# A change to a kernel

A Trainium2 kernel in raw Bass. Each change is traced through the code before it is run; then its result is given, and at the end why.

## The inputs

From the reference program:

~~~python
kernel_name = 'mk_adj_preln_d4_adj_r2_29eb0b'
~~~

The reference program's inputs, by name, type and shape:

~~~text
x: float32 [16, 512, 128]
adj: float32 [512, 512]
L0_gnn_Wg0: float32 [128, 128]
L0_gnn_bg0: float32 [128]
L0_gnn_Wg1: float32 [128, 128]
L0_gnn_bg1: float32 [128]
L0_gnn_Wih: float32 [4, 512, 128]
L0_gnn_Whh: float32 [4, 512, 128]
L0_gnn_bih: float32 [4, 512]
L0_gnn_bhh: float32 [4, 512]
L1_gnn_W: float32 [128, 128]
L1_gnn_a: float32 [256, 1]
L2_gnn_W1: float32 [256, 128]
L2_gnn_b1: float32 [256]
L2_gnn_g1: float32 [256]
L2_gnn_be1: float32 [256]
L2_gnn_W2: float32 [128, 256]
L2_gnn_b2: float32 [128]
L2_gnn_g2: float32 [128]
L2_gnn_be2: float32 [128]
L3_gnn_Wqkv: float32 [128, 384]
L3_gnn_Wo: float32 [128, 128]
~~~

## The kernel

This version passes the check below. Parts that the changes do not touch are left out, as marked.

~~~python
from contextlib import ExitStack
import concourse.bass as bass
from concourse import mybir
F32 = mybir.dt.float32
F32R = mybir.dt.float32r
ALU = mybir.AluOpType
ACT = mybir.ActivationFunctionType
P = 128
NB, T, D = 16, 512, 128
CH = T // P
SKIP = 4
HALVES = 2
MIX = 4
EPS = 1e-5
NEG = -1e30
SLOPE = 0.2
VECS = [("bih", 16), ("bg0", 1), ("b1", 2), ("g1", 2), ("be1", 2), ("b2", 1), ("g2", 1), ("be2", 1), ("a", 2)]
COL, _at = {}, 0
for _name, _n in VECS:
    COL[_name] = _at
    _at += _n
NVEC = _at
BHH_COL = 32
class Step:
    def __init__(self, j, slot, i=None, unroll=0):
        self.j, self.slot, self.i, self.unroll = j, slot, i, unroll
    def has(self, lag):
        return not isinstance(self.j, int) or 0 <= self.j - lag < NB
    def b(self, lag):
        return self.j - lag
    def ring(self, lag, n):
        return (self.slot - lag) % n
    def group(self, lag):
        at = (self.slot - lag) // MIX
        return at if self.i is None else self.i * (self.unroll // MIX) + at
    def member(self, lag):
        return (self.slot - lag) % MIX
    def from_(self, lag, n):
        return not isinstance(self.j, int) or self.j - lag >= n
def pipeline(eng, start, unroll, lags, step, between=lambda j: None, first=0):
    for j in range(first, start):
        step(Step(j, j))
        between(j)
    with eng.Fori(0, (NB - start) // unroll) as i:
        for k in range(unroll):
            step(Step(i * unroll + (start + k), start + k, i, unroll))
    for j in range(NB, NB + lags):
        step(Step(j, j))
        between(j)
def program(nc, x, adj, Wg0, bg0, Wg1, bg1, Wih, Whh, bih, bhh, gat_W, gat_a,
            W1, b1, g1, be1, W2, b2, g2, be2, Wqkv, Wo, out):
    ctx = ExitStack()
    with ctx:
        def sb(name, shape, dt=F32):
            return ctx.enter_context(nc.sbuf_tensor(name, shape, dt))
        def sem(name):
            return ctx.enter_context(nc.semaphore(name))
        bank = [ctx.enter_context(nc.psum_tensor(f"bank{i}", [P, 512], F32)) for i in range(8)]
        X = sb("x_stream", [P, NB, CH, D])
        A = sb("adj_rows", [P, CH, T])
        Ath = sb("adjT_hi", [P, CH, T], F32R)
        Atl = sb("adjT_lo", [P, CH, T], F32R)
        with nc.sbuf_tensor("col_hi", [P, NB, T], F32R) as Ch, nc.sbuf_tensor("col_lo", [P, NB, T], F32R) as Cl:
            pass
        ZK = sb("z_kept", [P, HALVES, NB, T])
# ... lines 66 to 69 left out
        V = sb("vec_cols", [P, 48])
# ... lines 71 to 111 left out
        SR = sb("scratch_r", [P, 8192], F32R)
        SF = sb("scratch_f", [P, 9728])
        Chm, Clm = (t.rearrange("p (n e) t -> p n (e t)", e=MIX).rearrange("p n (t e) -> p n t e", e=MIX)
                    for t in (Ch, Cl))
        def mixed(t, st, lag):
            return t[:, bass.ds(st.group(lag), 1), :, st.member(lag)].rearrange("p o t -> p (o t)")
# ... lines 118 to 137 left out
        N = carve(SF, 0, 4, CH, D)
# ... lines 139 to 155 left out
        TG = carve(SF, 0, 2, 4, T)
        CC = carve(SF, 4096, 2, T)
        TC = carve(SF, 5120, 2, T)
        HF = carve(SF, 6144, 2, T)
        TA = carve(SF, 7168, T)
        TB = carve(SF, 7680, T)
        HT = carve(SF, 9216, T)
        AG = carve(SF, 2560, T)
        U = carve(SF, 3072, 2, CH, T)
        PT = carve(SF, 7168, CH, T)
        NT = carve(SF, 2048, T)
# ... lines 167 to 169 left out
        RZ = carve(SF, 2048, 2, HALVES, T)
# ... lines 171 to 188 left out
        def apart(dve):
            pads.append(len(pads) % 32)
            dve.memset(pad[0:1, pads[-1]:pads[-1] + 1], 0.0)
        def ln_stats(dve, st, lag, nth):
            b, r = st.b(lag), st.ring(lag, 2)
            n = nth * NB + b
            if nth or st.from_(lag, 2):
                dve.wait_ge(ln_sums, n - 1)
            apart(dve)
            for c in range(CH):
                i = dve.bn_stats(stats[:, r, c, :], X[:, bass.ds(b, 1), c, :].rearrange("p o d -> p (o d)"))
            i.then_inc(ln_stats_done, 1)
# ... lines 201 to 224 left out
        def ln_apply(act, st, lag, nth, ring):
            b, r = st.b(lag), st.ring(lag, 2)
            n = nth * NB + b
            act.wait_ge(ln_scale_ready, n + 1)
            for c in range(CH):
                i = act.activation(N[:, st.ring(lag, ring), c, :],
                                   X[:, bass.ds(b, 1), c, :].rearrange("p o d -> p (o d)"),
                                   ACT.Relu, bias=nbias[:, r, c:c + 1], scale=rstd[:, r, c:c + 1])
            i.then_inc(ln_normed, 1)
        def product(pe, o, w, xv, first=True, last=True):
            pe.matmul(o, w[0], xv[0], start=first, stop=False)
            pe.matmul(o, w[0], xv[1], start=False, stop=False)
            return pe.matmul(o, w[1], xv[0], start=False, stop=last)
        def colb(t, b):
            return t[:, bass.ds(b, 1), :].rearrange("p o t -> p (o t)")
        def z_kept(h, b):
            return colb(ZK[:, h], b)
        def o_kept(b):
            return colb(ZK[:, 0], b)
# ... lines 244 to 249 left out
        ahat_tmp = sem("ahat_tmp")
        gate_mm = sem("gate_mm")
        cell_gates = sem("cell_gates")
        all_gates = sem("all_gates")
        cell_parts = sem("cell_parts")
        cell_new = sem("cell_new")
        cell_tanh = sem("cell_tanh")
        h_full, h_hi, h_split = sem("h_full"), sem("h_hi"), sem("h_split")
        def attention_events(name, events):
            return {k: sem(f"{name}_{k}") for k in events.split()}
        gat = attention_events("gat", "col t1 x_new t2 nt proj s1 s1_8 u e_top l_top bias relu v exp pt_mm pt_dve "
                               "pt_act ag_mm ag out_mm rden final")
        att = attention_events("att", "col t1 x_new t2 nt_hi nt w_hi w_split proj qt_hi qt sc u bias exp pt_mm "
                               "pt_dve pt_act ag_mm ag out_mm rden final")
        l2_hi, l2_split = sem("l2_h_hi"), sem("l2_h_split")
        l2_agg, l2_agg_hi, l2_agg_split = sem("l2_agg"), sem("l2_agg_hi"), sem("l2_agg_split")
        l2_z, l2_zkept, l2_zstats = sem("l2_z"), sem("l2_z_kept"), sem("l2_z_stats")
        bn_var, bn_rs, bn_ready = sem("bn_var"), sem("bn_rs"), sem("bn_ready")
        l2_relu = sem("l2_relu")
        l2_o, l2_o_stats, l2_kept = sem("l2_o"), sem("l2_o_stats"), sem("l2_o_kept")
        causal_ready, mask_ready = sem("causal_ready"), sem("mask_ready")
        out_dma = sem("out_dma")
        block = ctx.enter_context(nc.Block())
        GATES = (0, 2, 1, 3)
        def lstm_units(p):
            nb = {1: 1, 2: 2, 3: 2, 4: 4}[p]
            return nb, T // p, NB // (2 * nb)
        SUB, GAT0 = {1: 0}, {1: 0}
        for _p in range(1, SKIP + 1):
            _r = lstm_units(_p)[2]
            SUB[_p + 1] = SUB[_p] + _r * _p * 2
            GAT0[_p + 1] = GAT0[_p] + _r * 2 * (4 * _p - 1)
        def col_view(t, p, r, k, s):
            nb, nw, _ = lstm_units(p)
            n = nw * nb // MIX
            if p == 1:
                return t.rearrange("q g t e -> q (g t e)")[:, bass.ds(r * (2 * T) + k * T, T)]
            at, group = (0, r * 2 + k) if nb == MIX else (k * n, r)
            v = t[:, bass.ds(group, 1), at * p:(at + n) * p, :]
            return v.rearrange("q o (w s) e -> q (o w) s e", s=p)[:, :, s, :]
        def tile_view(v, p):
            nb, nw, _ = lstm_units(p)
            v = v[:, 0:nb * nw]
            return v if p == 1 else v.rearrange("q (w e) -> q w e", e=MIX)
        def lstm_loop(eng, body):
            for p in range(1, SKIP + 1):
                R_ = lstm_units(p)[2]
                after = (p + 1, 0) if 1 < p < SKIP else None
                body(p, 0, (p, 1) if p > 1 else None)
                if R_ > 2:
                    with eng.Fori(1, R_ - 1) as r:
                        body(p, r, (p, r + 1) if p > 1 else None)
                body(p, R_ - 1, after)
        def begun(p, r):
            return p > 2 or (p == 2 and not (isinstance(r, int) and r == 0))
        GROUPS = [("adj", 0), ("adj", 1), ("adj", 2), ("adj", 3), ("vec", 0), ("bg1", 0), ("rowsum", 0),
                  ("colsum", 0), ("diag", 0), ("deg", 0), ("tw", 0), ("dinv", 0), ("bnw", 0), ("fold", 0),
                  ("wih", 0), ("wih", 1), ("wih", 2), ("wih", 3), ("whh", 0), ("whh", 1), ("whh", 2),
                  ("ahat", 0), ("ahat", 1), ("ahat", 2), ("ahat", 3)]
        BANKS = [3, 4, 5, 6, 7, 7, 7] + [7] * 7 + [0, 1, 2, 3] + [1, 5, 7] + [4, 5, 6, 7]
        BEFORE_GCN, INPUT_WEIGHTS, STATE_WEIGHTS, A_HAT = range(0, 4), range(14, 18), range(18, 21), range(21, 25)
        WITH_GCN = {2: range(4, 7), 3: range(7, 8), 4: range(8, 9), 5: range(9, 11), 7: range(11, 14),
                    NB + 3: INPUT_WEIGHTS}
        L2_EARLY = {NB: range(0, 1), NB + 1: range(1, 2), NB + 2: range(2, 4), NB + 3: range(4, 6)}
        @block.sync
        def _(sp):
            xv = x.rearrange("b (c p) d -> p b c d", p=P)
            sp.dma_start(X[:, 0, :, :], xv[:, 0, :, :]).then_inc(in_x0, 16)
            sp.dma_start(A[:, :, :], adj.rearrange("(c p) s -> p c s", p=P)).then_inc(in_adj, 16)
            sp.dma_start(gcn_w32[:, 0, :], Wg0).then_inc(in_gcn_w, 16)
            sp.dma_start(gcn_w32[:, 1, :], Wg1).then_inc(in_gcn_w, 16)
            for q in range(4):
                for b in range(max(4 * q, 1), 4 * q + 4):
                    sp.dma_start(X[:, b, :, :], xv[:, b, :, :]).then_inc(in_x[q], 16)
                if q == 0:
                    r = 0
                    for ap, n in ((bih.rearrange("l (g d) -> (l g) d", d=P), 16), (bg0.rearrange("(o d) -> o d", o=1), 1),
                                  (b1.rearrange("(o d) -> o d", o=2), 2), (g1.rearrange("(o d) -> o d", o=2), 2),
                                  (be1.rearrange("(o d) -> o d", o=2), 2), (b2.rearrange("(o d) -> o d", o=1), 1),
                                  (g2.rearrange("(o d) -> o d", o=1), 1), (be2.rearrange("(o d) -> o d", o=1), 1),
                                  (gat_a.rearrange("(k o) u -> k (o u)", k=2), 2)):
                        sp.dma_start(vec_rows[r:r + n, :], ap).then_inc(in_vec, 16)
                        r += n
                    sp.dma_start(bhh_rows[0:16, :], bhh.rearrange("l (g d) -> (l g) d", d=P)).then_inc(in_vec, 16)
                    sp.dma_start(bg1_row[:, :], bg1.rearrange("(o d) -> o d", o=1)).then_inc(in_vec, 16)
                if q == 0:
                    sp.dma_start(gat_w[:, :], gat_W).then_inc(in_small, 16)
                    sp.dma_start(wo32[:, :], Wo).then_inc(in_small, 16)
                    sp.dma_start(stage_w[:, 0, :], gat_W).then_inc(in_small, 16)
                    sp.dma_start(stage_w[:, 4:6, :], W1.rearrange("(h p) d -> p h d", p=P)).then_inc(in_small, 16)
                    sp.dma_start(stage_w[:, 6:8, :], W2.rearrange("o (h d) -> o h d", h=2)).then_inc(in_small, 16)
                    sp.dma_start(stage_w[:, 1:4, :], Wqkv.rearrange("c (k d) -> c k d", k=3)).then_inc(in_small, 16)
            sp.dma_start(wih_rows[:, :, :], Wih.rearrange("l (g p) d -> p (l g) d", p=P)).then_inc(in_lstm, 16)
            sp.dma_start(whh_rows[:, :, :], Whh[1:SKIP].rearrange("l (g p) d -> p (l g) d", p=P)).then_inc(in_lstm, 16)
            sp.wait_ge(gat["final"], NB)
            sp.dma_start(A[:, :, :], adj.rearrange("(c p) s -> p c s", p=P)).then_inc(in_adj2, 16)
            ov = out.rearrange("b (c p) d -> p b c d", p=P)
            with sp.Fori(0, NB) as b:
                sp.wait_ge(att["final"], b + 1)
                sp.dma_start(ov[:, bass.ds(b, 1), :, :], X[:, bass.ds(b, 1), :, :]).then_inc(out_dma, 16)
            sp.wait_ge(out_dma, 16 * NB)
        @block.gpsimd
        def _(pool):
            pool.memset(ones[:, :], 1.0).then_inc(consts, 1)
            pool.memset(neg_half[:, :], -0.5).then_inc(consts, 1)
            pool.memset(d_eps[:, :], D * EPS).then_inc(consts, 1)
            pool.memset(quarter_d[:, :], D / 4).then_inc(consts, 1)
            pool.memset(sqrt_d[:, :], float(D) ** 0.5).then_inc(consts, 1)
            pool.wait_ge(consts, 1)
            pool.affine_select(out=ident[:, :], in_=ones[:, :], compare_op=ALU.is_equal, fill=0.0, base=0,
                               pattern=[[-1, P]], channel_multiplier=1).then_inc(consts, 1)
            pool.wait_ge(consts, 6)
            def gcn_step(st):
                if st.has(0):
                    ln_scale(pool, st, 0, 0)
            def gcn_between(j):
                if j == 5:
                    pool.wait_ge(deg_ready, 1)
                    pool.tensor_tensor(dinv[:, :], deg[:, :], neg_half[:, :], ALU.pow).then_inc(dinv_ready, 1)
            pipeline(pool, 8, 2, 0, gcn_step, gcn_between)
            def gat_step(st):
                if st.has(0):
                    b = st.b(0)
                    if isinstance(b, int) and b == 1:
                        pool.wait_ge(h_split, SUB[SKIP + 1])
                    if st.from_(0, 1):
                        pool.wait_ge(gat["t1"], b)
                    pool.tensor_tensor(HT, mixed(Chm, st, 0).bitcast(F32), mixed(Clm, st, 0).bitcast(F32),
                                       ALU.add).then_inc(gat["col"], 1)
                if st.has(1):
                    ln_scale(pool, st, 1, 1)
            pool.wait_ge(h_split, SUB[SKIP] + 2 * SKIP)
            pipeline(pool, 4, 4, 1, gat_step)
            pipeline(pool, 2, 2, 0, lambda st: ln_scale(pool, st, 0, 2))
            pool.wait_ge(bn_var, 1)
            pool.tensor_tensor(brs[:, 0:2], bve[:, 0:2], neg_half[:, 0:2], ALU.pow).then_inc(bn_rs, 1)
            pool.wait_ge(in_adj2, 16)
            for c in range(CH):
                blk = A[:, c, c * P:(c + 1) * P]
                pool.affine_select(out=blk, in_=blk, compare_op=ALU.is_ge, fill=NEG, base=0,
                                   pattern=[[-1, P]], channel_multiplier=1).then_inc(causal_ready, 1)
            pool.wait_ge(bn_var, 2)
            pool.tensor_tensor(brs[:, 2:3], bve[:, 2:3], neg_half[:, 0:1], ALU.pow).then_inc(bn_rs, 1)
            pipeline(pool, 2, 2, 0, lambda st: ln_scale(pool, st, 0, 3))
        @block.tensor
        def _(pe):
            pe.wait_ge(consts, 6)
            def transposes4(bk, srcs):
                for i, s in enumerate(srcs):
                    mm = pe.transpose(bank[bk][:, i * P:(i + 1) * P], s, ident[:, :])
                return mm
            def prepare(groups):
                for g in groups:
                    kind, c = GROUPS[g]
                    bk = bank[BANKS[g]]
                    if 4 <= g < INPUT_WEIGHTS[0] or g in A_HAT:
                        pe.wait_ge(prep_done, g if BANKS[g - 1] == BANKS[g] else g - c)
                    if g in INPUT_WEIGHTS and c == 3:
                        pe.wait_ge(gcn_z_sum, NB)
                    if g == STATE_WEIGHTS[0]:
                        pe.wait_ge(prep_done, INPUT_WEIGHTS[1] + 1)
                    if kind == "vec":
                        pe.wait_ge(in_vec, 16 * 11)
                        pe.transpose(bk[:, 0:NVEC], vec_rows[0:NVEC, :], ident[0:NVEC, 0:NVEC])
                        mm = pe.transpose(bk[:, BHH_COL:BHH_COL + 16], bhh_rows[0:16, :], ident[0:16, 0:16])
                    elif kind == "adj":
                        if c == 0:
                            pe.wait_ge(in_adj, 16)
                        mm = transposes4(BANKS[g], [A[:, t, c * P:(c + 1) * P] for t in range(CH)])
                    elif kind == "rowsum":
                        for c in range(CH):
                            pe.matmul(bk[:, :], ones_r[:, :], Ath[:, c, :], start=(c == 0), stop=False)
                            mm = pe.matmul(bk[:, :], ones_r[:, :], Atl[:, c, :], start=False, stop=(c == CH - 1))
                    elif kind == "colsum":
                        for c in range(CH):
                            mm = pe.matmul(bk[:, :], ones[:, :], A[:, c, :], start=(c == 0), stop=(c == CH - 1))
                    elif kind == "diag":
                        pe.wait_ge(diag_ready, 1)
                        mm = pe.matmul(bk[:, :], ones[:, :], diag_blocks.rearrange("p a b -> p (a b)"),
                                       start=True, stop=True)
                    elif kind == "bg1":
                        mm = pe.matmul(bk[:, 0:P], ones[0:1, :], bg1_row[:, :], start=True, stop=True)
                    elif kind == "tw":
                        pe.wait_ge(in_small, 16 * 6)
                        mm = transposes4(BANKS[g], [stage_w[:, i, :] for i in range(4)])
                    elif kind == "bnw":
                        mm = transposes4(BANKS[g], [stage_w[:, i, :] for i in range(4, 8)])
                    elif kind == "fold":
                        pe.matmul(bk[:, 0:2], tw[:, 0, :], V[:, COL["a"]:COL["a"] + 2], start=True, stop=True)
                        pe.matmul(bk[:, P:2 * P], tw[:, 1, :], tw[:, 2, :], start=True, stop=True)
                        mm = pe.matmul(bk[:, 2 * P:3 * P], tw[:, 3, :], wo32[:, :], start=True, stop=True)
                    elif kind == "deg":
                        mm = transposes4(BANKS[g], [deg_rows[:, c * P:(c + 1) * P] for c in range(CH)])
                    elif kind == "dinv":
                        pe.wait_ge(dinv_col, 1)
                        mm = transposes4(BANKS[g], [dinv_cols[:, c * P:(c + 1) * P] for c in range(CH)])
                    elif kind == "ahat":
                        pe.wait_ge(diag_ready, 2)
                        mm = transposes4(BANKS[g], [loops[:, c, :] if t == c else A[:, t, c * P:(c + 1) * P]
                                                    for t in range(CH)])
                    elif kind == "wih":
                        pe.wait_ge(in_lstm, 32)
                        mm = transposes4(BANKS[g], [wih_rows[:, 4 * c + k, :] for k in range(4)])
                    else:
                        mm = transposes4(BANKS[g], [whh_rows[:, 4 * c + k, :] for k in range(4)])
                    mm.then_inc(prep_mm, 1)
            prepare(BEFORE_GCN)
            pe.wait_ge(prep_done, CH)
            def gcn_step(st):
                if st.has(2):
                    b, r = st.b(2), st.ring(2, 2)
                    pe.wait_ge(gcn_h, b + 1)
                    if st.from_(2, 2):
                        pe.wait_ge(gcn_agg_split, b - 1)
                    for c in range(CH):
                        mm = product(pe, bank[r][:, :], (Hh[:, r, c, :], Hl[:, r, c, :]), (Ath[:, c, :], Atl[:, c, :]),
                                     c == 0, c == CH - 1)
                    mm.then_inc(gcn_agg, 1)
                if st.has(3):
                    b, r = st.b(3), st.ring(3, 2)
                    pe.wait_ge(gcn_agg_split, b + 1)
                    if st.from_(3, 2):
                        pe.wait_ge(gcn_z_sum, b - 1)
                    product(pe, bank[2 + r][:, :], (gcn_wh[:, 0, :], gcn_wl[:, 0, :]),
                            (Gh[:, r, :], Gl[:, r, :])).then_inc(gcn_z, 1)
                if st.has(4):
                    b, r = st.b(4), st.ring(4, 2)
                    pe.wait_ge(gcn_z_split, b + 1)
                    if st.from_(4, 2):
                        pe.wait_ge(gcn_y_sum, b - 1)
                    for c in range(CH):
                        cs = slice(c * P, (c + 1) * P)
                        mm = product(pe, bank[4 + r][:, cs], (Zh[:, r, cs], Zl[:, r, cs]),
                                     (gcn_wh[:, 1, :], gcn_wl[:, 1, :]))
                    mm.then_inc(gcn_y, 1)
                if st.has(5):
                    b, r = st.b(5), st.ring(5, 2)
                    pe.wait_ge(gcn_y_split, b + 1)
                    if st.from_(5, 1):
                        pe.wait_ge(gcn_o_split, b)
                    for c in range(CH):
                        mm = product(pe, bank[6][:, :], (Yh[:, r, c, :], Yl[:, r, c, :]), (Ath[:, c, :], Atl[:, c, :]),
                                     c == 0, c == CH - 1)
                    mm.then_inc(gcn_o, 1)
            pipeline(pe, 8, 2, 5, gcn_step, lambda j: prepare(WITH_GCN.get(j, ())))
            prepare(STATE_WEIGHTS)
            pe.wait_ge(gcn_o_split, NB)
            pe.wait_ge(prep_done, INPUT_WEIGHTS[-1] + 1)
            def lstm_pair(p, r, following):
                nb, nw, _ = lstm_units(p)
                if p == 2 and isinstance(r, int) and r == 0:
                    pe.wait_ge(prep_done, STATE_WEIGHTS[-1] + 1)
                if p > 1:
                    per = 2 * (p - 1) * nb // lstm_units(p - 1)[0]
                    pe.wait_ge(h_split, SUB[p - 1] + per * (r + 1))
                for s in range(p):
                    for k in range(2):
                        q = SUB[p] + (r * p + s) * 2 + k
                        if not (p == 1 and isinstance(r, int) and r == 0):
                            pe.wait_ge(all_gates, q - 1)
                        gates = [g for g in GATES if s > 0 or g != 1]
                        if p == 1 and k == 1 and isinstance(r, int) and r == 0:
                            pe.wait_ge(prep_done, STATE_WEIGHTS[-1] + 1)
                        xs = (col_view(Chm, p, r, k, s), col_view(Clm, p, r, k, s))
                        for g in gates:
                            o = tile_view(bank[4 * k + g], p)
                            gs = slice(g * P, (g + 1) * P)
                            mm = product(pe, o, (WXh[:, p - 1, gs], WXl[:, p - 1, gs]), xs, True, s == 0)
                            if s == 0:
                                mm.then_inc(gate_mm, 1)
                        if s > 0:
                            pe.wait_ge(h_split, q - 1)
                            hs = (tile_view(STh[:, k, :], p), tile_view(STl[:, k, :], p))
                            for g in gates:
                                o = tile_view(bank[4 * k + g], p)
                                gs = slice(g * P, (g + 1) * P)
                                product(pe, o, (WHh[:, p - 2, gs], WHl[:, p - 2, gs]), hs, False,
                                        True).then_inc(gate_mm, 1)
            lstm_loop(pe, lstm_pair)
            def back_to_rows(st, s):
                b = st.b(0)
                pe.wait_ge(s["col"], b + 1)
                if st.from_(0, 1):
                    pe.wait_ge(s["x_new"], b)
                transposes4(0, [HT[:, c * P:(c + 1) * P] for c in range(CH)]).then_inc(s["t1"], 1)
            def rows_to_col(st, s, nth):
                b, r = st.b(1), st.ring(1, 4)
                pe.wait_ge(ln_normed, nth * NB + b + 1)
                if st.from_(1, 1):
                    pe.wait_ge(s["nt"], b)
                transposes4(1, [N[:, r, c, :] for c in range(CH)]).then_inc(s["t2"], 1)
            def attend(st, s):
                b, r = st.b(4), st.ring(4, 4)
                pe.wait_ge(s["pt_act"], 2 * b + 2)
                pe.wait_ge(s["pt_dve"], 2 * b + 2)
                if st.from_(4, 1):
                    pe.wait_ge(s["final"], b)
                for c in range(CH):
                    t0 = 0 if s is gat else c * P
                    mm = pe.matmul(bank[7][:, t0:T], N[:, r, c, :], PT[:, c, t0:T], start=(c == 0), stop=(c == CH - 1))
                mm.then_inc(s["ag_mm"], 1)
            def project_out(st, s, w):
                pe.wait_ge(s["ag"], st.b(4) + 1)
                for c in range(CH):
                    mm = pe.matmul(bank[7][:, c * P:(c + 1) * P], AG[:, c * P:(c + 1) * P], w, start=True, stop=True)
                mm.then_inc(s["out_mm"], 1)
            def probs_t(st, s, c, bk):
                b = st.b(3)
                pe.wait_ge(s["exp"], 4 * b + c + 1)
                if c >= 2:
                    pe.wait_ge(s["pt_act"] if c % 2 == 0 else s["pt_dve"], 2 * b + 1)
                elif st.from_(3, 1):
                    pe.wait_ge(s["pt_act"] if c % 2 == 0 else s["pt_dve"], 2 * b)
                n = CH if s is gat else c + 1
                transposes4(bk + c % 2, [U[:, st.ring(3, 2), c, i * P:(i + 1) * P] for i in range(n)]
                            ).then_inc(s["pt_mm"], 1)
# ... lines 566 to 613 left out
            def gat_between(j):
                if j == 0:
                    prepare(A_HAT)
                if j == NB + 2:
                    pe.wait_ge(gat["s1"], NB)
                    pe.wait_ge(gat["u"], CH * NB)
                for k in L2_EARLY.get(j, ()):
                    l2_step(Step(k, k))
            pe.wait_ge(all_gates, SUB[SKIP + 1])
            pipeline(pe, 8, 4, 4, gat_step, gat_between)
            pipeline(pe, 6, 2, 3, l2_step, first=6)
            def l2b_step(st):
                b, r = st.b(0), st.ring(0, 2)
                pe.wait_ge(l2_relu, b + 1)
                if st.from_(0, 2):
                    pe.wait_ge(l2_kept, b - 1)
                for h in range(HALVES):
                    mm = pe.matmul(bank[6 + r][:, :], w2_cols[:, h, :], RZ[:, r, h, :], start=(h == 0),
                                   stop=(h == HALVES - 1))
                mm.then_inc(l2_o, 1)
            pipeline(pe, 4, 2, 0, l2b_step)
            def att_step(st):
                def scores(c):
                    b, r = st.b(2), st.ring(2, 2)
                    w = (c + 1) * P
                    if c >= 2 or st.from_(2, 1):
                        pe.wait_ge(att["u"], 4 * b + c - 1)
                    q = slice(c * P, w)
                    product(pe, bank[3 + c % 2][:, 0:w], (QTh[:, r, q], QTl[:, r, q]),
                            (NTh[:, r, 0:w], NTl[:, r, 0:w])).then_inc(att["sc"], 1)
# ... lines 644 to 668 left out
                    probs_t(st, att, 2, 5)
                    probs_t(st, att, 3, 5)
            pe.wait_ge(att["w_split"], 1)
            pe.wait_ge(l2_kept, NB)
            pipeline(pe, 8, 4, 4, att_step)
        @block.scalar
        def _(act):
            act.wait_ge(consts, 6)
            act.activation(s1x[:, 0:1], ones[:, 0:1], ACT.Tanh)
            act.activation(ones_r[:, :], ones[:, :], ACT.Copy).then_inc(prep_hi, 1)
            act.wait_ge(in_gcn_w, 32)
            act.activation(gcn_wh[:, :, :], gcn_w32[:, :, :], ACT.Copy).then_inc(prep_hi, 1)
            def prepare(groups):
                for g in groups:
                    kind, c = GROUPS[g]
                    bk = bank[BANKS[g]][:, :]
                    if kind in ("adj", "bnw", "wih", "whh"):
                        act.wait_ge(prep_mm, g + 1)
                    if kind == "adj":
                        i = act.activation(Ath[:, c, :], bk, ACT.Copy)
                    elif kind == "bnw":
                        i = act.activation(bn_wh[:, :, :].rearrange("p a b -> p (a b)"), bk[:, 0:HALVES * P], ACT.Copy)
                    elif kind == "wih":
                        i = act.activation(WXh[:, c, :], bk, ACT.Copy, scale=1.0 if c == 0 else 0.5)
                    elif kind == "whh":
                        i = act.activation(WHh[:, c, :], bk, ACT.Copy, scale=0.5)
                    elif kind == "ahat":
                        act.wait_ge(ahat_tmp, c + 1)
                        i = act.activation(Ath[:, c, :], Th[:, c, :], ACT.Copy)
                    else:
                        continue
                    i.then_inc(prep_hi, 1)
            def gcn_step(st):
                if st.has(1):
                    b = st.b(1)
                    if st.from_(1, 2):
                        act.wait_ge(gcn_h, b - 1)
                    ln_apply(act, st, 1, 0, 2)
                if st.has(2):
                    b, r = st.b(2), st.ring(2, 2)
                    act.wait_ge(gcn_agg, b + 1)
                    if st.from_(2, 2):
                        act.wait_ge(gcn_z, b - 1)
                    act.activation(Gh[:, r, :], bank[r][:, :], ACT.Copy).then_inc(gcn_agg_hi, 1)
                if st.has(3):
                    b, r = st.b(3), st.ring(3, 2)
                    act.wait_ge(gcn_z_sum, b + 1)
                    if st.from_(3, 2):
                        act.wait_ge(gcn_y, b - 1)
                    act.activation(Zh[:, r, :], T1[:, r, :], ACT.Relu).then_inc(gcn_z_hi, 1)
                if st.has(4):
                    b, r = st.b(4), st.ring(4, 2)
                    act.wait_ge(gcn_y_sum, b + 1)
                    if st.from_(4, 2):
                        act.wait_ge(gcn_o, b - 1)
                    act.activation(Yh[:, r, :, :].rearrange("p a b -> p (a b)"), T2[:, r, :],
                                   ACT.Copy).then_inc(gcn_y_hi, 1)
                if st.has(5):
                    b = st.b(5)
                    act.wait_ge(gcn_o, b + 1)
                    act.activation(mixed(Chm, st, 5), bank[6][:, :], ACT.Relu).then_inc(gcn_o_hi, 1)
            pipeline(act, 8, 4, 5, gcn_step, lambda j: prepare(BEFORE_GCN if j == 0 else WITH_GCN.get(j, ())))
            prepare(STATE_WEIGHTS)
            def gates(p, r, s, k):
                q = SUB[p] + (r * p + s) * 2 + k
                order = [g for g in GATES if s > 0 or g != 1]
                base = GAT0[p] + r * 2 * (4 * p - 1) + (k * 3 if s == 0 else 6 + (s - 1) * 8 + k * 4)
                if not (p == 1 and isinstance(r, int) and r == 0):
                    act.wait_ge(h_full, q - 1)
                for n, g in enumerate(order):
                    act.wait_ge(gate_mm, base + n + 1)
                    i = act.activation(tile_view(TG[:, k, g, :], p), tile_view(bank[4 * k + g], p), ACT.Tanh,
                                       bias=lstm_bias[:, p - 1, g:g + 1], scale=1.0 if g == 2 else 0.5)
                    if n == len(order) - 2:
                        i.then_inc(cell_gates, 1)
                i.then_inc(all_gates, 1)
            def tanh_c(p, r, s, k):
                q = SUB[p] + (r * p + s) * 2 + k
                act.wait_ge(cell_new, q + 1)
                act.activation(tile_view(TC[:, k, :], p), tile_view(CC[:, k, :], p), ACT.Tanh,
                               scale=0.5).then_inc(cell_tanh, 1)
            def lstm_pair(p, r, following):
                for s in range(p):
                    for k in range(2):
                        if s + k > 0 or not begun(p, r):
                            gates(p, r, s, k)
                        if following and s == p - 1 and k == 1:
                            gates(*following, 0, 0)
                        if p > 1:
                            tanh_c(p, r, s, k)
                        elif k == 1:
                            tanh_c(p, r, 0, 0)
                            tanh_c(p, r, 0, 1)
            lstm_loop(act, lstm_pair)
            def pt_copy(st, lag, c, s, bk):
                b = st.b(lag)
                act.wait_ge(s["pt_mm"], 4 * b + c + 1)
                if c == 0 and st.from_(lag, 1):
                    act.wait_ge(s["ag_mm"], b)
                n = CH if s is gat else c + 1
                act.activation(PT[:, 0:n, c * P:(c + 1) * P],
                               bank[bk][:, 0:n * P].rearrange("p (a b) -> p a b", b=P), ACT.Copy).then_inc(s["pt_act"], 1)
            def exp_row(st, lag, c, s):
                b, r = st.b(lag), st.ring(lag, 2)
                w = T if s is gat else (c + 1) * P
                if c == 0:
                    act.wait_ge(s["bias"], b + 1)
                    if s is gat:
                        act.wait_ge(s["v"], 4 * b + 4)
                    if st.from_(lag, 2):
                        act.wait_ge(s["rden"], b - 1)
                act.activation(U[:, r, c, 0:w], U[:, r, c, 0:w], ACT.Exp, bias=soft_b[:, r, c:c + 1],
                               accum_out=den[:, r, c:c + 1]).then_inc(s["exp"], 1)
            def attended(st, lag, s):
                b = st.b(lag)
                act.wait_ge(s["ag_mm"], b + 1)
                if st.from_(lag, 1):
                    act.wait_ge(s["out_mm"], b)
                act.activation(AG, bank[7][:, :], ACT.Copy).then_inc(s["ag"], 1)
            def gat_step(st):
                def relu_part(c):
                    b = st.b(2)
                    if c == 0:
                        act.wait_ge(gat["s1_8"], b + 1)
                    act.wait_ge(gat["u"], 4 * b + c + 1)
                    if c >= 1 or st.from_(2, 1):
                        act.wait_ge(gat["v"], 4 * b + c)
                    act.activation(bank[6][:, :], U[:, st.ring(2, 2), c, :], ACT.Relu, bias=s1x[:, c:c + 1],
                                   scale=1.0 - SLOPE).then_inc(gat["relu"], 1)
# ... lines 798 to 835 left out
            def gat_between(j):
                if j == 0:
                    prepare(A_HAT)
                for k in L2_EARLY.get(j, ()):
                    if k == 1:
                        act.wait_ge(gat["ag_mm"], NB - 2)
                    l2_step(Step(k, k))
            act.wait_ge(h_split, SUB[SKIP + 1])
            pipeline(act, 8, 4, 4, gat_step, gat_between)
            pipeline(act, 6, 2, 3, l2_step, first=6)
            def l2b_step(st):
                b, r = st.b(0), st.ring(0, 2)
                if st.from_(0, 2):
                    act.wait_ge(l2_o, b - 1)
                for h in range(HALVES):
                    i = act.activation(RZ[:, r, h, :], z_kept(h, b), ACT.Relu, bias=bbi[:, h:h + 1],
                                       scale=bsc[:, h:h + 1])
                i.then_inc(l2_relu, 1)
            act.wait_ge(bn_ready, 1)
            pipeline(act, 4, 2, 0, l2b_step)
            def att_step(st):
                if st.has(4):
# ... lines 858 to 887 left out
            act.wait_ge(bn_ready, 2)
            pipeline(act, 8, 4, 5, att_step)
        @block.vector
        def _(dve):
            n = [0]
            def then(i):
                n[0] += 1
                i.then_inc(dve_chain, 1)
                dve.wait_ge(dve_chain, n[0])
            hi = [2]
            def split_lo(dst, src, hi_ap, scale=None):
                hi[0] += 1
                dve.wait_ge(prep_hi, hi[0])
                h = hi_ap.bitcast(F32)
                if scale is None:
                    i = dve.tensor_tensor(dst, src, h, ALU.subtract)
                else:
                    i = dve.scalar_tensor_tensor(out=dst, in0=src, scalar=scale, in1=h, op0=ALU.mult, op1=ALU.subtract)
                return i
            def prepare_gcn():
                dve.wait_ge(prep_hi, 2)
                then(dve.tensor_tensor(gcn_wl[:, :, :], gcn_w32[:, :, :], gcn_wh[:, :, :].bitcast(F32), ALU.subtract))
                prepare(BEFORE_GCN)
                for c in range(CH):
                    i = dve.tensor_tensor(diag_blocks[:, c, :], A[:, c, c * P:(c + 1) * P], ident[:, :], ALU.mult)
                i.then_inc(diag_ready, 1)
            def prepare(groups):
                for g in groups:
                    kind, c = GROUPS[g]
                    bk = bank[BANKS[g]][:, :]
                    if kind not in ("adj", "bnw", "wih", "whh"):
                        dve.wait_ge(prep_mm, g + 1)
                    if kind == "vec":
                        then(dve.tensor_copy(V[:, 0:NVEC], bk[:, 0:NVEC]))
                        then(dve.tensor_copy(V[:, BHH_COL:BHH_COL + 16], bk[:, BHH_COL:BHH_COL + 16]))
                        lb = lstm_bias[:, :, :].rearrange("p a b -> p (a b)")
                        then(dve.tensor_tensor(lb, V[:, 0:16], V[:, BHH_COL:BHH_COL + 16], ALU.add))
                        for s in (slice(0, 2), slice(3, 4)):
                            then(dve.tensor_scalar(lstm_bias[:, :, s], lstm_bias[:, :, s], 0.5, None, ALU.mult))
                        i = dve.tensor_copy(s1[:, 0:1], V[:, 0:1])
                    elif kind == "adj":
                        i = split_lo(Atl[:, c, :], bk, Ath[:, c, :])
                    elif kind == "rowsum":
                        then(dve.tensor_copy(deg_rows, bk))
                        i = dve.tensor_scalar(bias_deg, deg_rows, V[:, COL["bg0"]:COL["bg0"] + 1], None, ALU.mult)
                    elif kind == "colsum":
                        i = dve.tensor_tensor(deg_t, bk, deg_rows, ALU.add)
                    elif kind == "diag":
                        dve.wait_ge(prep_done, g)
                        i = dve.scalar_tensor_tensor(out=deg_rows, in0=deg_t, scalar=1.0, in1=bk, op0=ALU.add,
                                                     op1=ALU.subtract)
                    elif kind == "bg1":
                        i = dve.tensor_copy(bg1_all[:, :], bk[:, 0:P])
                    elif kind == "tw":
                        i = dve.tensor_copy(tw.rearrange("p a b -> p (a b)"), bk)
                    elif kind == "bnw":
                        split_lo(bn_wl[:, :, :].rearrange("p a b -> p (a b)"), bk[:, 0:HALVES * P],
                                 bn_wh[:, :, :].rearrange("p a b -> p (a b)"))
                        i = dve.tensor_copy(w2_cols[:, :, :].rearrange("p a b -> p (a b)"), bk[:, HALVES * P:4 * P])
                    elif kind == "fold":
                        then(dve.tensor_copy(gat_v[:, :], bk[:, 0:2]))
                        then(dve.tensor_scalar(gat_v2[:, :], ones[:, :], gat_v[:, 1:2], None, ALU.mult))
                        then(dve.tensor_scalar(w_qk[:, :], bk[:, P:2 * P], float(D) ** -0.5, None, ALU.mult))
                        i = dve.tensor_copy(w_vo[:, :], bk[:, 2 * P:3 * P])
                    elif kind == "deg":
                        dve.tensor_copy(deg[:, :], bk.rearrange("p (c q) -> p c q", q=P)[:, :, 0]).then_inc(deg_ready, 1)
                        i = dve.tensor_copy(s1[:, 0:1], ones[:, 0:1])
                    elif kind == "dinv":
                        i = dve.tensor_copy(dinv_all, bk)
                    elif kind == "ahat":
                        dve.scalar_tensor_tensor(out=Th[:, c, :], in0=bk, scalar=dinv[:, c:c + 1], in1=dinv_all,
                                                 op0=ALU.mult, op1=ALU.mult).then_inc(ahat_tmp, 1)
                        continue
                    elif kind == "wih":
                        i = split_lo(WXl[:, c, :], bk, WXh[:, c, :], 1.0 if c == 0 else 0.5)
                    else:
                        i = split_lo(WHl[:, c, :], bk, WHh[:, c, :], 0.5)
                    i.then_inc(prep_done, 1)
            def inverse_roots():
                dve.wait_ge(dinv_ready, 1)
                for c in range(CH):
                    i = dve.tensor_scalar(dinv_cols[:, c * P:(c + 1) * P], ones[:, :], dinv[:, c:c + 1], None, ALU.mult)
                i.then_inc(dinv_col, 1)
            def gcn_step(st):
                if st.has(0):
                    b, r = st.b(0), st.ring(0, 2)
                    if isinstance(st.j, int) and st.j == 0:
                        dve.wait_ge(in_x0, 16)
                    elif isinstance(st.j, int):
                        dve.wait_ge(in_x[st.j // 4], 64 if st.j >= 4 else 48)
                    else:
                        for q in range(1, 4):
                            dve.wait_ge(in_x[q], 64)
                    ln_stats(dve, st, 0, 0)
                if st.has(1):
                    b, r = st.b(1), st.ring(1, 2)
                    dve.wait_ge(ln_normed, b + 1)
                    if st.from_(1, 2):
                        dve.wait_ge(gcn_agg, b - 1)
                    dve.tensor_copy(Hh[:, r, :, :], N[:, r, :, :]).then_inc(gcn_hh, 1)
                    dve.wait_ge(gcn_hh, b + 1)
                    dve.tensor_tensor(Hl[:, r, :, :], N[:, r, :, :], Hh[:, r, :, :].bitcast(F32),
                                      ALU.subtract).then_inc(gcn_h, 1)
                if st.has(2):
                    b, r = st.b(2), st.ring(2, 2)
                    dve.wait_ge(gcn_agg_hi, b + 1)
                    dve.tensor_tensor(Gl[:, r, :], bank[r][:, :], Gh[:, r, :].bitcast(F32),
                                      ALU.subtract).then_inc(gcn_agg_split, 1)
                if st.has(3):
                    b, r = st.b(3), st.ring(3, 2)
                    dve.wait_ge(gcn_z, b + 1)
                    dve.tensor_tensor(T1[:, r, :], bank[2 + r][:, :], bias_deg, ALU.add).then_inc(gcn_z_sum, 1)
                if st.has(4):
                    b, r = st.b(4), st.ring(4, 2)
                    dve.wait_ge(gcn_y, b + 1)
                    dve.tensor_tensor(T2[:, r, :].rearrange("p (a b) -> p a b", b=P),
                                      bank[4 + r][:, :].rearrange("p (a b) -> p a b", b=P),
                                      bg1_all[:, None, :].to_broadcast([P, CH, P]), ALU.add).then_inc(gcn_y_sum, 1)
                if st.has(3):
                    b, r = st.b(3), st.ring(3, 2)
                    dve.wait_ge(gcn_z_hi, b + 1)
                    dve.scalar_tensor_tensor(out=Zl[:, r, :], in0=T1[:, r, :], scalar=0.0,
                                             in1=Zh[:, r, :].bitcast(F32), op0=ALU.max,
                                             op1=ALU.subtract).then_inc(gcn_z_split, 1)
                if st.has(4):
                    b, r = st.b(4), st.ring(4, 2)
                    dve.wait_ge(gcn_y_hi, b + 1)
                    dve.tensor_tensor(Yl[:, r, :, :].rearrange("p a b -> p (a b)"), T2[:, r, :],
                                      Yh[:, r, :, :].rearrange("p a b -> p (a b)").bitcast(F32),
                                      ALU.subtract).then_inc(gcn_y_split, 1)
                if st.has(5):
                    b = st.b(5)
                    dve.wait_ge(gcn_o_hi, b + 1)
                    dve.scalar_tensor_tensor(out=mixed(Clm, st, 5), in0=bank[6][:, :], scalar=0.0,
                                             in1=mixed(Chm, st, 5).bitcast(F32), op0=ALU.max,
                                             op1=ALU.subtract).then_inc(gcn_o_split, 1)
            def gcn_between(j):
                if j == 0:
                    prepare_gcn()
                prepare(WITH_GCN.get(j, ()))
                if j == 6:
                    inverse_roots()
            pipeline(dve, 8, 4, 5, gcn_step, gcn_between)
            prepare(STATE_WEIGHTS)
            def cell(p, r, s, k):
                q = SUB[p] + (r * p + s) * 2 + k
                ti, tg, tf = (tile_view(TG[:, k, g, :], p) for g in (0, 2, 1))
                cc = tile_view(CC[:, k, :], p)
                dve.wait_ge(cell_gates, q + 1)
                if s == 0:
                    dve.scalar_tensor_tensor(out=cc, in0=ti, scalar=1.0, in1=tg, op0=ALU.add,
                                             op1=ALU.mult).then_inc(cell_new, 1)
                    return
                ta, tb = tile_view(TA, p), tile_view(TB, p)
                dve.scalar_tensor_tensor(out=ta, in0=ti, scalar=1.0, in1=tg, op0=ALU.add, op1=ALU.mult)
                dve.scalar_tensor_tensor(out=tb, in0=tf, scalar=1.0, in1=cc, op0=ALU.add,
                                         op1=ALU.mult).then_inc(cell_parts, 1)
                dve.wait_ge(cell_parts, PARTS[p] + (r * (p - 1) + s - 1) * 2 + k + 1)
                dve.scalar_tensor_tensor(out=cc, in0=tb, scalar=0.5, in1=ta, op0=ALU.mult,
                                         op1=ALU.add).then_inc(cell_new, 1)
            def h_value(p, r, s, k):
                q = SUB[p] + (r * p + s) * 2 + k
                dve.wait_ge(all_gates, q + 1)
                dve.wait_ge(cell_tanh, q + 1)
                dve.scalar_tensor_tensor(out=tile_view(HF[:, k, :], p), in0=tile_view(TG[:, k, 3, :], p), scalar=1.0,
                                         in1=tile_view(TC[:, k, :], p), op0=ALU.add, op1=ALU.mult).then_inc(h_full, 1)
            def h_parts(p, r, s, k):
                if s < p - 1:
                    return tile_view(STh[:, k, :], p), tile_view(STl[:, k, :], p)
                return col_view(Chm, p, r, k, s), col_view(Clm, p, r, k, s)
            def h_high(p, r, s, k):
                dve.wait_ge(h_full, SUB[p] + (r * p + s) * 2 + k + 1)
                dve.tensor_copy(h_parts(p, r, s, k)[0], tile_view(HF[:, k, :], p)).then_inc(h_hi, 1)
            def h_low(p, r, s, k):
                dve.wait_ge(h_hi, SUB[p] + (r * p + s) * 2 + k + 1)
                dh, dl = h_parts(p, r, s, k)
                dve.tensor_tensor(dl, tile_view(HF[:, k, :], p), dh.bitcast(F32), ALU.subtract).then_inc(h_split, 1)
            def lstm_pair(p, r, following):
                for s in range(p):
                    for k in range(2):
                        if s + k > 0 or not begun(p, r):
                            cell(p, r, s, k)
                        if following and s == p - 1 and k == 1:
                            cell(*following, 0, 0)
                        if p > 1:
                            h_value(p, r, s, k)
                            h_high(p, r, s, k)
                            h_low(p, r, s, k)
                        elif k == 1:
                            for part in (h_value, h_high, h_low):
                                part(p, r, 0, 0)
                                part(p, r, 0, 1)
            PARTS = {1: 0}
            for p in range(1, SKIP + 1):
                PARTS[p + 1] = PARTS[p] + lstm_units(p)[2] * 2 * (p - 1)
            lstm_loop(dve, lstm_pair)
            def xb(b):
                return X[:, bass.ds(b, 1), :, :].rearrange("p o c d -> p (o c d)")
            def pt_copy(st, c, s, bk):
                b = st.b(3)
                dve.wait_ge(s["pt_mm"], 4 * b + c + 1)
                if c == 1 and st.from_(3, 1):
                    dve.wait_ge(s["ag_mm"], b)
                m = CH if s is gat else c + 1
                dve.tensor_copy(PT[:, 0:m, c * P:(c + 1) * P],
                                bank[bk + 1][:, 0:m * P].rearrange("p (a b) -> p a b", b=P)).then_inc(s["pt_dve"], 1)
            def inverse_sums(st, s):
                b, r = st.b(4), st.ring(4, 2)
                if st.from_(4, 1):
                    dve.wait_ge(s["final"], b)
                dve.reciprocal(rden[:, :], den[:, r, :]).then_inc(s["rden"], 1)
            def add_out(st, s):
                b = st.b(4)
                dve.wait_ge(s["rden"], b + 1)
                dve.wait_ge(s["out_mm"], b + 1)
                for c in range(CH):
                    xc = X[:, bass.ds(b, 1), c, :].rearrange("p o d -> p (o d)")
                    i = dve.scalar_tensor_tensor(out=xc, in0=bank[7][:, c * P:(c + 1) * P], scalar=rden[:, c:c + 1],
                                                 in1=xc, op0=ALU.mult, op1=ALU.add)
                i.then_inc(s["final"], 1)
            def gat_step(st):
                def u_row(c):
                    b, r = st.b(2), st.ring(2, 2)
                    dve.tensor_tensor_reduce(U[:, r, c, :], bank[2 + r][:, :], A[:, c, :], 1.0, NEG, ALU.add,
                                             ALU.max, top[:, c:c + 1]).then_inc(gat["u"], 1)
                def v_row(c):
                    b, r = st.b(2), st.ring(2, 2)
                    dve.wait_ge(gat["relu"], 4 * b + c + 1)
                    dve.scalar_tensor_tensor(out=U[:, r, c, :], in0=U[:, r, c, :], scalar=SLOPE, in1=bank[6][:, :],
                                             op0=ALU.mult, op1=ALU.add).then_inc(gat["v"], 1)
# ... lines 1118 to 1198 left out
            def gat_between(j):
                if j == 0:
                    prepare(A_HAT)
                if j == 1:
                    for g in A_HAT:
# ... lines 1204 to 1207 left out
                    dve.wait_ge(mask_ready, 1)
                for k in L2_EARLY.get(j, ()):
                    l2_step(Step(k, k))
            pipeline(dve, 8, 4, 4, gat_step, gat_between)
            dve.wait_ge(gat["final"], NB)
            pipeline(dve, 6, 2, 3, l2_step, first=6)
            def bn_params(lo, hi_, gain, beta, bias, k):
                w = slice(lo, hi_)
# ... lines 1216 to 1228 left out
            def l2b_step(st):
                b, r = st.b(0), st.ring(0, 2)
                dve.wait_ge(l2_o, b + 1)
                apart(dve)
                dve.bn_stats(bst2[:, bass.ds(b, 1), :].rearrange("p o s -> p (o s)"),
                             bank[6 + r][:, :]).then_inc(l2_o_stats, 1)
                dve.tensor_copy(o_kept(b), bank[6 + r][:, :]).then_inc(l2_kept, 1)
            pipeline(dve, 4, 2, 0, l2b_step)
            dve.wait_ge(l2_o_stats, NB)
            then(dve.bn_aggr(bmv[:, 2, :], bst2[:, :, :].rearrange("p b s -> p (b s)")))
# ... lines 1239 to 1252 left out
                def low(dst, bk, high):
                    return dve.tensor_tensor(dst, bank[bk][:, :], high.bitcast(F32), ALU.subtract)
# ... lines 1255 to 1289 left out
            dve.wait_ge(causal_ready, CH)
            pipeline(dve, 8, 4, 4, att_step)
INPUTS = ["x", "adj", "L0_gnn_Wg0", "L0_gnn_bg0", "L0_gnn_Wg1", "L0_gnn_bg1", "L0_gnn_Wih", "L0_gnn_Whh",
          "L0_gnn_bih", "L0_gnn_bhh", "L1_gnn_W", "L1_gnn_a", "L2_gnn_W1", "L2_gnn_b1", "L2_gnn_g1", "L2_gnn_be1",
          "L2_gnn_W2", "L2_gnn_b2", "L2_gnn_g2", "L2_gnn_be2", "L3_gnn_Wqkv", "L3_gnn_Wo"]
def kernel(**inputs):
# ... lines 1296 to 1300 left out
    for name in INPUTS:
        a = np.ascontiguousarray(inputs[name])
        arrays[f"in_{name}"] = a
        args.append(nc.dram_tensor(f"in_{name}", a.shape, mybir.dt.from_np(a.dtype), kind="ExternalInput").ap())
    args.append(nc.dram_tensor("out_x", (NB, T, D), F32, kind="ExternalOutput").ap())
# ... lines 1306 to 1309 left out
~~~

## The check

Each version is built for the chip and then run in the instruction-level simulator with its race detector on. The run must end, and the outputs must be finite and agree with the reference within bounds. A version can fail by a data race, a semaphore race, a deadlock, NaN or inf, wrong values, a read of memory that it has not written, or a refusal by the build. The simulator fills memory that was never written with NaN and refuses most reads of bytes that still belong to an earlier tile.

## Change 1, to the kernel above

~~~diff
--- before.py
+++ after.py
@@ -308,8 +308,8 @@
                   ("ahat", 0), ("ahat", 1), ("ahat", 2), ("ahat", 3)]
         BANKS = [3, 4, 5, 6, 7, 7, 7] + [7] * 7 + [0, 1, 2, 3] + [1, 5, 7] + [4, 5, 6, 7]
         BEFORE_GCN, INPUT_WEIGHTS, STATE_WEIGHTS, A_HAT = range(0, 4), range(14, 18), range(18, 21), range(21, 25)
-        WITH_GCN = {2: range(4, 7), 3: range(7, 8), 4: range(8, 9), 5: range(9, 11), 7: range(11, 14),
-                    NB + 3: INPUT_WEIGHTS}
+        WITH_GCN = {2: range(4, 7), 3: range(7, 8), 4: range(8, 9), 5: range(9, 10), 6: range(10, 11), 7: range(11, 12),
+                    8: range(12, 13), 9: range(13, 14), NB + 3: INPUT_WEIGHTS}
         L2_EARLY = {NB: range(0, 1), NB + 1: range(1, 2), NB + 2: range(2, 4), NB + 3: range(4, 6)}
         @block.sync
         def _(sp):
@@ -491,7 +491,7 @@
                         mm = product(pe, bank[6][:, :], (Yh[:, r, c, :], Yl[:, r, c, :]), (Ath[:, c, :], Atl[:, c, :]),
                                      c == 0, c == CH - 1)
                     mm.then_inc(gcn_o, 1)
-            pipeline(pe, 8, 2, 5, gcn_step, lambda j: prepare(WITH_GCN.get(j, ())))
+            pipeline(pe, 10, 2, 5, gcn_step, lambda j: prepare(WITH_GCN.get(j, ())))
             prepare(STATE_WEIGHTS)
             pe.wait_ge(gcn_o_split, NB)
             pe.wait_ge(prep_done, INPUT_WEIGHTS[-1] + 1)
@@ -727,7 +727,7 @@
                     b = st.b(5)
                     act.wait_ge(gcn_o, b + 1)
                     act.activation(mixed(Chm, st, 5), bank[6][:, :], ACT.Relu).then_inc(gcn_o_hi, 1)
-            pipeline(act, 8, 4, 5, gcn_step, lambda j: prepare(BEFORE_GCN if j == 0 else WITH_GCN.get(j, ())))
+            pipeline(act, 10, 2, 5, gcn_step, lambda j: prepare(BEFORE_GCN if j == 0 else WITH_GCN.get(j, ())))
             prepare(STATE_WEIGHTS)
             def gates(p, r, s, k):
                 q = SUB[p] + (r * p + s) * 2 + k
@@ -1027,7 +1027,7 @@
                 prepare(WITH_GCN.get(j, ()))
                 if j == 6:
                     inverse_roots()
-            pipeline(dve, 8, 4, 5, gcn_step, gcn_between)
+            pipeline(dve, 10, 2, 5, gcn_step, gcn_between)
             prepare(STATE_WEIGHTS)
             def cell(p, r, s, k):
                 q = SUB[p] + (r * p + s) * 2 + k
~~~

### Trace

1. The diff by hunks.
- `WITH_GCN`: groups 9 to 13 spread over more steps: deg at j=5, tw at 6, dinv at 7, bnw at 8, fold at 9. These use bank 7, `prep_mm`, `prep_hi` and `prep_done`.
- PE `gcn_step` pipeline: start 8 becomes 10, unroll stays 2.
- ACT pipeline: `(8, 4)` becomes `(10, 2)`. This touches the rings of `N`, `Gh`, `Zh`, `Yh`, and `mixed(Chm, st, 5)`.
- DVE pipeline: `(8, 4)` becomes `(10, 2)`, with the matching lows and `mixed(Clm, st, 5)`.

2. Trip coverage. `eng.Fori(0, (NB - start) // unroll)` gives (16-10)//2 = 3 trips on each engine. They cover j = 10,11 / 12,13 / 14,15, and the epilogue runs j = 16..20. Every batch is visited once, so the increments total the same as before. Pool keeps `(8, 2)`, also covering 16 batches, with its `j == 5` hook in its prologue.

3. Can the moved groups deadlock? The order 9, 10, 11, 12, 13 is unchanged on all engines.
- At j=5 PE issues deg and DVE raises `deg_ready`. Pool raises `dinv_ready` after its step 5.
- At j=6 DVE handles tw (`prep_mm` >= 11), then `inverse_roots()` raises `dinv_col`.
- At j=7 PE waits `prep_done` >= 11, met by the tw copy, and then `dinv_col` >= 1.
- At j=8 PE waits `prep_done` >= 12 and ACT waits `prep_mm` >= 13. `prep_hi` goes from 6 to 7, and DVE's `hi[0]` also reaches 7 there.
- At j=9 fold waits `prep_done` >= 13, and tw was written at j=6.

These waits close the chain. Bank 7 is not used by `gcn_step`, whose banks are 0 to 6. The placement of the scratch operands is left out, so nothing is charged there.

4. Two-deep rings. `ring` is `(self.slot - lag) % n`. Loop slots are 10 and 11, and at lag 1 they give 1, 0. For j=12, b=11 has ring 1, and slot 10 also gives 9%2=1. Unroll 2 preserves every two-deep ring. The `in_x` waits also hold: j=8,9 take `in_x[2]` >= 64, and loop trips wait for `in_x[1..3]`.

5. Does the four-way interleave survive unroll 2? `mixed` uses `st.group(lag)` and `st.member(lag)`. The group is `self.i * (self.unroll // MIX) + at`. With unroll 2 and `MIX = 4`, `unroll // MIX` is 0, so the group no longer depends on i. Members come from the slot alone. At lag 5:
- slot 10: (10-5)//4 = 1, member 1;
- slot 11: 6//4 = 1, member 2.

Before, slots were 8..11 with unroll//MIX = 1: b = 3..6 went to (0,3),(1,0),(1,1),(1,2) and the next trip shifted by one group.

6. Trips after the change, ACT into `Chm` and DVE into `Clm`:
- i=0, b=5,6: (1,1),(1,2), correct.
- i=1, b=7,8: again (1,1),(1,2), where (1,3),(2,0) are due.
- i=2, b=9,10: again (1,1),(1,2), where (2,1),(2,2) are due.

The epilogue is static: j=16 gives b=11 at (2,3), and j=20 gives b=15 at (3,3). So columns (1,3), (2,0), (2,1), (2,2) receive no GCN output, in `Ch` or `Cl`. Columns (1,1) and (1,2) end with batches 9 and 10.

7. Do the repeated writes race? ACT overwrites (1,1) after `gcn_o` >= b+1, and PE produced that after `gcn_o_split` >= b, so DVE has finished its previous batch. DVE's read of `Chm` waits on `gcn_o_hi`. No unordered pair arises.

8. First reader. `lstm_pair` at p=1 reads `col_view(Chm, 1, r, k, 0)`, a flat slice at r*1024 + k*512. A group is 2048 elements, so r=2 starts group 1 and takes all four members, member 3 included. No printed write reaches member 3 before this. PE's waits are `gcn_o_split` >= 16 and `prep_done`, both of which are met, so it proceeds. `ZK` shares the released space, but its writers belong to the later l2 stage. Whether a left-out carve stages finite data there is not visible. On the printed lines the bytes are still the NaN fill.

9. Propagation. `product` multiplies the weights by these columns, so NaN reaches banks 4*k+g. ACT's Tanh then writes it to `TG`, and DVE carries it to `CC`, `HF` and the output. Had the bytes held finite leftovers written through `Ch` itself, the result would instead be wrong values, since batches 5 and 6 are replaced anyway.

10. Weighing. The preparation moves and semaphores hold. The `unroll // MIX` collapse is certain on every schedule. The run should progress past GCN and meet NaN from unfilled columns in the first LSTM layer. The nearest alternatives are a report naming an unwritten read, or wrong values.

Verdict before the run: it produces NaN or inf (chance of passing: 2 in 100).

### Result

The version read memory that it had not written, or went out of bounds.

~~~text
RuntimeError: Attempt to read data for sbuf tensor col_hi (id: 10) accessed memory that's partially uninitialized
~~~

## Trying a fix

Steps 5, 6 and 8 already found it: `col_hi` is `Ch`, partially uninitialized because the zero group stride leaves (1,3) and three later columns unwritten. A repair needs unroll 4 wherever `mixed` is used, and a start past 9 dividing evenly: 12, on ACT and DVE alone.

~~~diff
--- before.py
+++ after.py
@@ -728,5 +728,5 @@
                     act.wait_ge(gcn_o, b + 1)
                     act.activation(mixed(Chm, st, 5), bank[6][:, :], ACT.Relu).then_inc(gcn_o_hi, 1)
-            pipeline(act, 10, 2, 5, gcn_step, lambda j: prepare(BEFORE_GCN if j == 0 else WITH_GCN.get(j, ())))
+            pipeline(act, 12, 4, 5, gcn_step, lambda j: prepare(BEFORE_GCN if j == 0 else WITH_GCN.get(j, ())))
             prepare(STATE_WEIGHTS)
             def gates(p, r, s, k):
@@ -1028,5 +1028,5 @@
                 if j == 6:
                     inverse_roots()
-            pipeline(dve, 10, 2, 5, gcn_step, gcn_between)
+            pipeline(dve, 12, 4, 5, gcn_step, gcn_between)
             prepare(STATE_WEIGHTS)
             def cell(p, r, s, k):
~~~

The single trip covers j=12..15, writing b=7..10 to (1,3), (2,0), (2,1), (2,2); static steps write the other twelve batches. Hooks at 8 and 9 stay in the prologue, and PE at `(10, 2)` needs only two-deep rings, with unchanged counts. The risks are a loop of one trip, and left-out scratch placements that the later bnw and fold groups might touch. The earlier run reached the column read, which makes the latter less likely. Chance of passing: 90 in 100.

The patched version passed the check.

The run confirms that `(12, 4)` on ACT and DVE, beside PE's `(10, 2)`, passes; the patched version was not run on a chip. This cures the fault and keeps the new `WITH_GCN`. On ACT and DVE it takes the steps j=10 and j=11 out of the dynamic loop, leaving a loop of one trip. "A repair needs unroll 4" is too strict: in a single trip `i` is 0, so by the code `(10, 6)` would also place every column rightly, untested. The passing run therefore does not exercise the trip term of `group` in this pipeline.

## Why change 1 failed

The deciding rule is in `Step.group`: the trip index is scaled by `self.unroll // MIX`, so over more than one trip the group is right only when the unroll is a multiple of `MIX = 4`. The earlier `(8, 4)` on ACT and DVE met this; PE could keep an unroll of 2 because its `gcn_step` never calls `mixed`. By the code a chip would be harmed too: four columns would hold stale bytes and batches 5 to 8 would be overwritten (not run).

The trace in hindsight. The cause was found, but the forecast kind was wrong: the run stopped at the read itself. Steps 5 and 6 decided the cause, and step 8 named the likely reader; the message names no instruction.

Step 9 is false in "NaN reaches banks 4*k+g", "ACT's Tanh then writes it to `TG`" and "DVE carries it to `CC`, `HF` and the output": the read was refused, so no product of the unwritten bytes was formed. Step 10 is false in "meet NaN from unfilled columns": an uninitialised read was reported, which that step kept only as an alternative.

Step 8's list of PE's waits is incomplete: at r=2, k=0 PE also waits for `all_gates` >= 3, which the gates of the earlier tiles meet, so it still proceeds. Its doubt about left-out staging is settled: some of those bytes were unwritten. The patched version keeps the new `WITH_GCN` and PE's `(10, 2)`, which clears the two together in the simulator.

To carry over. When a change alters a pipeline's unroll, evaluate every index that divides the unroll by a layout factor, here `self.unroll // MIX`, over two trips. If a tile is left partly unwritten, find the first read that covers the unwritten part, because here the checker stopped there before any NaN spread.
